# A change to a kernel

A Trainium2 kernel in raw Bass. Each change is traced through the code before it is run; then its result is given, and at the end why.

## The inputs

From the reference program:

~~~python
kernel_name = 'mk_gnn_preln_d2_gnn_r8_c24c81'
~~~

The reference program's inputs, by name, type and shape:

~~~text
x: float32 [12500, 16]
src: int32 [400000]
dst: int32 [400000]
edge_weight: float32 [400000]
L0_gnn_W1: float32 [64, 32]
L0_gnn_b1: float32 [64]
L0_gnn_W2: float32 [16, 64]
L0_gnn_b2: float32 [16]
L1_gnn_w0: float32 [16, 128]
L1_gnn_b0: float32 [128]
L1_gnn_w1: float32 [128, 128]
L1_gnn_b1: float32 [128]
L1_gnn_w2: float32 [128, 128]
L1_gnn_b2: float32 [128]
L1_gnn_w3: float32 [128, 16]
L1_gnn_b3: float32 [16]
~~~

## The kernel

This version passes the check below. Parts that the changes do not touch are left out, as marked.

~~~python
from contextlib import ExitStack
import numpy as np
import concourse.bass as bass
from concourse import mybir
F32 = mybir.dt.float32
I32 = mybir.dt.int32
I16 = mybir.dt.int16
BF16 = mybir.dt.bfloat16
ALU = mybir.AluOpType
ACT = mybir.ActivationFunctionType
AX = mybir.AxisListType
P = 128
U = 8
BE = U * P
# ... lines 15 to 21 stand in the diff
    HID = w1.shape[0]
    NW = -(-N // P)
    NP = NW * P
    PADN = NP - 1
    LASTN = N - (NW - 1) * P
    NT = -(-E // (2 * BE)) * 2 * U
    NB = NT // U
# ... lines 29 to 36 left out
    with ExitStack() as ctx:
        def sb(name, shape, dt=F32):
            return ctx.enter_context(nc.sbuf_tensor(name, shape, dt))
        def sem(name):
            return ctx.enter_context(nc.semaphore(name))
        def dram(name, shape, dt=F32):
            return nc.dram_tensor(name, shape, dt, kind="Internal").ap()
# ... lines 44 to 46 left out
        tab_sheaf = dram("tab_sheaf", (NP, DT))
        tab_gcn = [dram("tab_gcn0", (NP, D)), dram("tab_gcn1", (NP, HID)),
# ... lines 49 to 58 stand in the diff
        srcI = sb("srcI", [P, CT], I32)
        big = sb("big", [P, NP])
        agg = sb("agg", [P, NW, D + 1])
# ... lines 62 to 72 stand in the diff
        rcnt = sb("rcnt", [1, 3, NBR])
        bmm = sb("bmm", [P, 2, 4])
        w1T = sb("w1T", [2 * D, P])
        w2T = sb("w2T", [P, 2 * D])
        wn1 = sb("wn1", [P, 2 * D])
        wn2 = sb("wn2", [D, P])
        b1c = sb("b1c", [P, 1])
        b2r = sb("b2r", [P, 2 * D])
# ... lines 81 to 127 stand in the diff
        nat_in = sem("nat_in")
        nat_f = sem("nat_f")
# ... lines 130 to 139 left out
        hist_end = sem("hist_end")
# ... lines 141 to 146 left out
        tab_out = [sem(f"tab_out{p}") for p in range(5)]
        ix_ready = [sem(f"ix_ready{p}") for p in range(5)]
# ... lines 149 to 154 stand in the diff
        rows_done = sem("rows_done")
        xt_ready = sem("xt_ready")
        xT_done = sem("xT_done")
        xT_copied = sem("xT_copied")
        hid_done = sem("hid_done")
        hid_copied = sem("hid_copied")
        uv_done = sem("uv_done")
        msg_ready = sem("msg_ready")
        sum_done = sem("sum_done")
        sum_copied = sem("sum_copied")
        pool_steps = sem("pool_steps")
        pe_steps = sem("pe_steps")
        dve_steps = sem("dve_steps")
# ... lines 168 to 186 left out
        def gview(p, h):
            flat = g[:, h].rearrange("p u f -> p (u f)")
            return flat[:, 0:U * GF[p]].rearrange("p (u f) -> p u f", f=GF[p])
        def window_sums(p):
            return wide if AF[p] == HID else agg[:, :, 0:AF[p]]
        def visits(eng, b):
            first = eng.value_load(rng[0:1, bass.ds(b, 1), 0:1], min_val=0, max_val=NB * NW - 1)
            end = eng.value_load(rng[0:1, bass.ds(b, 1), 1:2], min_val=1, max_val=NB * NW)
            shift = eng.value_load(rng[0:1, bass.ds(b, 1), 2:3], min_val=-NB * NW, max_val=NW - 1)
            return first, end, shift
        def window(w):
            return nc.s_assert_within(w, 0, NW - 1, skip_runtime_bounds_check_because=(
                "a body's visits go from the window of its least dst to that of its greatest"))
        def roots(act, k):
            v = (st[:, 1, :], st[:, 2, :], st[:, 2, :], st[:, 1, :])[k]
            act.wait_ge(need_root, k + 1)
            act.activation(v, v, ACT.Sqrt).then_inc(root_done, 1)
# ... lines 204 to 209 stand in the diff
                to = to.rearrange("t (c p) -> t c p", p=P)
                sp.dma_start(to[:, 0:FC, :], t[0:FC * P * P].rearrange("(c t p) -> t c p", c=FC, p=P)).then_inc(nat_in, 16)
                sp.dma_start(to[0:LASTT, FC, :], t[FC * P * P:E].rearrange("(t p) -> t p", p=P)).then_inc(nat_in, 16)
            sp.dma_start(xin[:, 0:NW - 1, :], rows(x[0:(NW - 1) * P], D)).then_inc(x_in, 16)
            sp.dma_start(xin[0:LASTN, NW - 1, :], x[(NW - 1) * P:N]).then_inc(x_in, 16)
            sp.dma_start(wn1[0:H0, 0:2 * D], W1).then_inc(wt_in, 16)
            sp.dma_start(wn1[H0:P, 0:D], W1[:, D:2 * D]).then_inc(wt_in, 16)
            sp.dma_start(wn1[H0:P, D:2 * D], W1[:, 0:D]).then_inc(wt_in, 16)
            sp.dma_start(wn2[:, 0:H0], W2).then_inc(wt_in, 16)
            sp.dma_start(wn2[:, H0:P], W2).then_inc(wt_in, 16)
            sp.dma_start(b1c[0:H0, :], b1.rearrange("(h o) -> h o", o=1)).then_inc(consts_dma, 16)
            sp.dma_start(b1c[H0:P, :], b1.rearrange("(h o) -> h o", o=1)).then_inc(consts_dma, 16)
            sp.dma_start(b2r[:, 0:D], b2.partition_broadcast(P)).then_inc(consts_dma, 16)
            sp.dma_start(b2r[:, D:2 * D], b2.partition_broadcast(P)).then_inc(consts_dma, 16)
# ... lines 224 to 227 left out
            sp.dma_start(c3r[:], c3.partition_broadcast(P)).then_inc(consts_dma, 16)
            sp.wait_ge(nat_f, 1)
            for a, t in ((0, src_flat), (1, dst_flat)):
                sp.dma_start(t.rearrange("(c t p) -> t c p", c=CH, p=P),
                             nat[a].rearrange("t (c p) -> t c p", p=P)).then_inc(flat_out, 16)
            sp.wait_ge(flat_out, 32)
            sp.wait_ge(turned_out, 3 * -(-CH // 4))
            sp.dma_start(bodies, dst_flat.rearrange("(r e) -> r e", e=4 * BE)).then_inc(bodies_in, 16)
# ... lines 236 to 240 left out
            sp.dma_start(rows(tab_sheaf, DT), hn[:]).then_inc(tab_out[0], 16)
            def row_loads(b, h):
                for to, t in ((drow[h], dst_flat), (srow[h], src_flat)):
# ... lines 244 to 258 stand in the diff
            for p in range(1, 5):
                sp.wait_ge(tab_ready[p], 1)
                sp.dma_start(rows(tables[p], GF[p]), window_sums(p)).then_inc(tab_out[p], 16)
            sp.wait_ge(y_ready, 1)
            sp.dma_start(rows(out[0:(NW - 1) * P], D), y[:, 0:NW - 1, :]).then_inc(stored, 16)
            sp.dma_start(out[(NW - 1) * P:N], y[0:LASTN, NW - 1, :]).then_inc(stored, 16)
# ... lines 265 to 282 stand in the diff
                                            bass.IndirectOffsetOnAxis(ap=ix[:, h, u:u + 1], axis=0)
                                            ).then_inc(gathered[p][h], 16)
            pool.wait_ge(zeroed, 1)
            for q in range(Q):
# ... lines 287 to 301 stand in the diff
                        pool.sem_inc(pool_steps, 1)
                        pool.indirect_dma_start(acc_src[u % Q],
# ... lines 304 to 309 stand in the diff
                    for h in range(2):
                        b = 2 * i + h
                        pool.wait_ge(ix_ready[p], b + 1)
                        pool.sem_inc(pool_steps, 1)
# ... lines 314 to 322 stand in the diff
                if k >= 2:
# ... lines 324 to 395 stand in the diff
                        for j in range(NU):
                            mm = pe.matmul(bank[3 + j // 4][:, (j % 4) * P:(j % 4 + 1) * P], wg[0][:],
                                           zT[0:D, j, :], start=True, stop=True)
                        mm.then_inc(zH_done[k], 1)
                    pe.wait_ge(zR_copied[k], s + 1)
                    fout = HID if k < 2 else D
                    for j in range(NU):
                        mm = pe.matmul(bank[5 + j // 4][:, (j % 4) * P:(j % 4) * P + fout], zR[:, j, :],
                                       wg[k + 1][:], start=True, stop=True)
                    mm.then_inc(zW_done[k], 1)
            for p in range(1, 5):
                with pe.Fori(0, NB // 2) as i:
                    for h in range(2):
                        b = 2 * i + h
                        first, end, shift = visits(pe, b)
                        pe.wait_ge(gathered[p][h], 16 * U * (i + 1))
# ... lines 412 to 418 stand in the diff
                act.wait_ge(turned, k + 1)
                to = (srcT, dstT, whT)[a][:, c * P:(c + n) * P]
                if a == 2:
                    act.mul(to, bank[1 + k % 2][:, 0:n * P], 0.5).then_inc(turned_out, 1)
                else:
# ... lines 424 to 446 stand in the diff
                for s in range(NW // NU):
                    act.wait_ge(zT_done[k], s + 1)
                    for t in range(-(-NU // 4)):
                        n = min(4, NU - 4 * t)
                        if k == 0:
                            last = act.copy(zT[0:D, 4 * t:4 * t + n, :].rearrange("p u f -> p (u f)"),
# ... lines 453 to 456 left out
                    if k == 0:
                        last.then_inc(zT_copied[k], 1)
# ... lines 459 to 463 left out
                    last.then_inc(zR_copied[k], 1)
        @block.vector
        def _(dve):
            for a in range(2):
                dve.memset(nat[a].bitcast(I32)[:, FC * P:CT], PADN)
            dve.memset(nat[2][:, FC * P:CT], 0.0)
            dve.memset(xin[:], 0.0)
            dve.drain().then_inc(pads_set, 1)
# ... lines 472 to 477 stand in the diff
                last = dve.tensor_copy(nat[a], nat[a].bitcast(I32))
            last.then_inc(nat_f, 1)
            dve.wait_ge(wt_turned, 1)
            dve.tensor_copy(w1T[:], bank[7][0:2 * D, 0:P])
            dve.memset(w2T[:], 0.0)
# ... lines 483 to 535 left out
            for a, t in enumerate((srcT, dstT)):
# ... lines 537 to 540 left out
                dve.tensor_copy(digit[2 * a + 1], digit_i[1])
                dve.drain()
                dve.tensor_scalar(digit_i[1], digit_i[0], P - 1, None, ALU.bitwise_and)
# ... lines 544 to 556 stand in the diff
            dve.tensor_scalar(st[:, 2, :], bank[0][:, 0:NW], 1e-5, None, ALU.max)
            root(st[:, 2, :], 1)
# ... lines 559 to 564 stand in the diff
            next_indices(0, 0, 0)
            next_indices(0, 1, 1)
            v4 = prod.rearrange("p (u k f) -> p u k f", k=7, f=D)
# ... lines 568 to 661 stand in the diff
            dve.drain()
            dve.tensor_tensor(sc[0], sc[0], sc[2], ALU.add)
            dve.drain()
            dve.tensor_tensor(sc[0], sc[0], agg[:, :, 0:D], ALU.add)
# ... lines 666 to 684 left out
            t0 = agg[:, :, 0:D]
            dve.tensor_tensor(t0, xin[:], dinv2[:].unsqueeze(2).to_broadcast([P, NW, D]), ALU.mult)
            dve.drain().then_inc(tab_ready[1], 1)
            def scaled(s, p, n, f):
# ... lines 689 to 694 stand in the diff
                with dve.Fori(0, NB // 2) as i:
                    for h in range(2):
                        b = 2 * i + h
                        first, end, shift = visits(dve, b)
# ... lines 699 to 708 stand in the diff
                            dve.drain()
                        next_indices(p, b + 2, h)
# ... lines 711 to 713 left out
                fin, fout = AF[p], AF[p + 1]
                nxt = window_sums(p + 1)
                for s in range(NW // NU):
                    n = s * NU
                    dve.tensor_tensor(z[:, :, 0:fin], ws[:, n:n + NU, :],
                                      dinv[:, n:n + NU].unsqueeze(2).to_broadcast([P, NU, fin]),
                                      ALU.mult).then_inc(z_ready[k], 1)
# ... lines 721 to 736 left out
def kernel(**inputs):
    import numpy as _np
    import concourse.bacc as _bacc
    from concourse import mybir as _mybir
    from concourse.bass_utils import run_bass_kernel_spmd as _run
    nc = _bacc.Bacc("TRN2", target_bir_lowering=False, num_devices=1)
    arrays, args = {}, []
    for name in _INS:
# ... lines 745 to 750 stand in the diff
    return r.results[0]["out_0"]
~~~

## The check

Each version is built for the chip and then run in the instruction-level simulator with its race detector on. The run must end, and the outputs must be finite and agree with the reference within bounds. A version can fail by a data race, a semaphore race, a deadlock, NaN or inf, wrong values, a read of memory that it has not written, or a refusal by the build. The simulator fills memory that was never written with NaN and refuses most reads of bytes that still belong to an earlier tile.

## Change 1, to the kernel above

~~~diff
--- before.py
+++ after.py
@@ -15,7 +15,24 @@
 Q = 4
 FILL = 32
 NREG = 3
-def build(nc, x, src, dst, edge_weight, W1, b1, W2, b2, w0, c0, w1, c1, w2, c2, w3, c3, out):
+def constants(NW):
+    part = np.arange(P)
+    group = np.arange(P // 16)
+    f = np.concatenate([
+        np.eye(P),
+        part[:, None] + P * np.arange(NW)[None],
+        np.broadcast_to(P * np.arange(NW), (P, NW)),
+        np.where(group < part[:, None] // 16, 2.0 ** 20, group == part[:, None] // 16),
+        2.0 ** (1 - part[:, None] % 16),
+        P * NW + part[:, None],
+        np.ones((P, 1)),
+    ], 1).astype(np.float32)
+    b = np.concatenate([
+        (group == part[:, None] // 16) * 2.0 ** -(part[:, None] % 16),
+        np.broadcast_to(np.repeat(part, U), (P, P * U)),
+    ], 1)
+    return f, b
+def build(nc, x, src, dst, edge_weight, W1, b1, W2, b2, w0, c0, w1, c1, w2, c2, w3, c3, const_f, const_b, out):
     N, D = x.shape
     E = src.shape[0]
     H0 = W1.shape[0]
@@ -49,10 +66,21 @@
                    dram("tab_gcn2", (NP, HID)), dram("tab_gcn3", (NP, D))]
         acc_src = [dram(f"acc_src{q}", (NP + P, D)) for q in range(Q)]
         iota = sb("iota", [P, NP], I16)
-        nodeid = sb("nodeid", [P, NW])
-        ident = sb("ident", [P, P])
-        later = sb("later", [P, P])
-        trash = sb("trash", [P, 1])
+        cf = sb("cf", list(const_f.shape))
+        cb = sb("cb", list(const_b.shape), BF16)
+        k = [0]
+        def column(n):
+            k[0] += n
+            return cf[:, k[0] - n:k[0]]
+        ident = column(P)
+        nodeid = column(NW)
+        winbase = column(NW)
+        bit_w = column(P // 16)
+        bit_t = column(1)
+        trash = column(1)
+        one = column(1)
+        bits = cb[:, 0:P // 16]
+        digits = cb[:, P // 16:].rearrange("p (n u) -> p n u", u=U)
         srcT = sb("srcT", [P, CT])
         dstT = sb("dstT", [P, CT])
         whT = sb("whT", [P, CT])
@@ -62,11 +90,13 @@
         xin = sb("xin", [P, NW, D])
         y = sb("y", [P, NW, D])
         hn = sb("hn", [P, NW, DT])
+        hn3 = sb("hn3", [P, 3, NW, D + 1], BF16)
         g = sb("g", [P, 2, U, HID])
         oh = sb("oh", [P, U, P])
         ix = sb("ix", [P, 2, U], I32)
         six = sb("six", [P, 2, U], I32)
         sums = sb("sums", [P, 2, U, D])
+        cb_zero = sb("cb_zero", [P, U * (D + 1)], BF16)
         rng = sb("rng", [1, NBR, NREG], I32)
         rrow = sb("rrow", [1, 2, NBR])
         rint = sb("rint", [1, 2, NBR], I32)
@@ -81,47 +111,54 @@
         wg = [sb("wg0", [D, HID]), sb("wg1", [HID, HID]), sb("wg2", [HID, HID]), sb("wg3", [HID, D])]
         cg = [sb(f"cg{k}", [HID, 1]) for k in range(3)]
         c3r = sb("c3r", [P, D])
-        xt = sb("xt", [P, U, 2 * D + 1])
+        xt = sb("xt", [P, 2, U, 2 * D + 2])
         st = sb("st", [P, 4, NW])
         dinv = sb("dinv", [P, NW])
         dinv2 = sb("dinv2", [P, NW])
         sm = sb("sm", [P, 8, U, 2])
         dots = sb("dots", [P, U, 7])
+        bitsum = sb("bitsum", [P, U, P // 16])
         nat = [big[:, a * CT:(a + 1) * CT] for a in range(3)]
         bodies = big[0:NBR // 4, 0:4 * BE]
         NTH = NT // 2
         digit = [big[:, a * NTH:(a + 1) * NTH].bitcast(BF16) for a in range(4)]
         digit_i = [big[:, 4 * NTH + a * NT:4 * NTH + (a + 1) * NT].bitcast(I32) for a in range(2)]
-        hist = [g[:, a].rearrange("p u f -> p (u f)").bitcast(BF16)[:, 0:U * (P + NW)] for a in range(2)]
+        hist = [g[:, a].rearrange("p u f -> p (u f)").bitcast(BF16)[:, 0:U * (P + NW)].rearrange(
+            "p (n u) -> p n u", u=U) for a in range(2)]
         off = [0]
         def carve(n):
             off[0] += n
             return big[:, off[0] - n:off[0]]
         drow = [carve(BE) for _ in range(2)]
         srow = [carve(BE) for _ in range(2)]
-        ohT = carve(BE)
-        eq = carve(BE)
-        eqm = carve(BE)
+        ohT = carve(BE // 2).bitcast(BF16)
+        ohs = carve(BE // 2).bitcast(BF16).rearrange("p (n u) -> p n u", u=U)
+        dif = carve(BE)
+        eq = [carve(BE // 2).bitcast(BF16) for _ in range(2)]
         hid = carve(BE)
         xT = carve(BE)
         prod = carve(U * 7 * D)
         uv = carve(U * 2 * D)
         q1 = carve(U * 2 * D)
         q2 = carve(U * 2 * D)
-        msg_d = carve(U * (D + 1)).rearrange("p (u f) -> p u f", f=D + 1)
-        msg_s = carve(U * D).rearrange("p (u f) -> p u f", f=D)
+        MF = 2 * D + 1
+        msg = carve(U * MF).rearrange("p (u f) -> p u f", f=MF)
+        left = carve(U * MF).rearrange("p (u f) -> p u f", f=MF)
+        msg3 = carve(3 * U * MF // 2).bitcast(BF16).rearrange("p (k u f) -> p k u f", k=3, f=MF)
+        drel = carve(U // 2).bitcast(BF16)
         assert off[0] <= NP
         sc = [big[:, k * NW * D:(k + 1) * NW * D].rearrange("p (w f) -> p w f", f=D) for k in range(Q)]
+        agg_rest = big[:, NP - NW * (D + 1):NP].rearrange("p (w f) -> p w f", f=D + 1)
         wide = big[:].rearrange("p (w f) -> p w f", f=HID)
         NU = 7 if NW % 7 == 0 else 2
-        z = sb("z", [P, NU, HID])
-        zT = sb("zT", [P, NU, P])
-        zR = sb("zR", [P, NU, P])
-        assert NW % NU == 0
+        z, zT = g[:, 0, 0:NU, :], g[:, 1, 0:NU, :]
+        zR = oh[:, 0:NU, :]
+        assert NW % NU == 0 and NU <= U
         bank = [ctx.enter_context(nc.psum_tensor(f"bank{k}", [P, 512], F32)) for k in range(8)]
         pT = [bank[1], bank[2]]
         pH = [bank[3], bank[4]]
         consts_dma = sem("consts_dma")
+        iota_made = sem("iota_made")
         x_in = sem("x_in")
         iota_done = sem("iota_done")
         pads_set = sem("pads_set")
@@ -149,6 +186,13 @@
         gathered = [[sem(f"gathered{p}_{h}") for h in range(2)] for p in range(5)]
         oh_ready = [sem(f"oh_ready{p}") for p in range(5)]
         agg_done = [sem(f"agg_done{p}") for p in range(5)]
+        ohs_ready = sem("ohs_ready")
+        parts_ready = sem("parts_ready")
+        xd_full = sem("xd_full")
+        uv_taken = sem("uv_taken")
+        eq_ready = sem("eq_ready")
+        six_ready = sem("six_ready")
+        srows_done = sem("srows_done")
         row_in = [sem("row_in0"), sem("row_in1")]
         ohT_ready = sem("ohT_ready")
         xd_done = sem("xd_done")
@@ -204,6 +248,8 @@
         block = ctx.enter_context(nc.Block())
         @block.sync
         def _(sp):
+            sp.dma_start(cf[:], const_f).then_inc(iota_done, 16)
+            sp.dma_start(cb[:], const_b).then_inc(iota_done, 16)
             sp.wait_ge(pads_set, 1)
             for a, t in enumerate((src, dst, edge_weight)):
                 to = nat[a] if a == 2 else nat[a].bitcast(I32)
@@ -244,15 +290,19 @@
                     sp.dma_start(to, t[bass.ds(b * BE, BE)].partition_broadcast(P)).then_inc(row_in[h], 16)
             row_loads(0, 0)
             row_loads(1, 1)
+            sp.wait_ge(rows_done, 1)
+            sp.wait_ge(srows_done, 1)
+            row_loads(2, 0)
             with sp.Fori(0, NB // 2) as i:
                 for h in range(2):
                     b = 2 * i + h
-                    sp.wait_ge(rows_done, b + 1)
-                    row_loads(b + 2, h)
+                    sp.wait_ge(rows_done, b + 2)
+                    sp.wait_ge(srows_done, b + 2)
+                    row_loads(b + 3, 1 - h)
             for q in range(Q):
                 sp.wait_ge(scattered[q], FILL + 16 * (U // Q) * NB)
-            for h in range(2):
-                sp.wait_ge(row_in[h], 32 * (NB // 2 + 1))
+            for h, n in ((0, NB // 2 + 2), (1, NB // 2 + 1)):
+                sp.wait_ge(row_in[h], 32 * n)
             sp.wait_ge(agg_done[0], 1)
             for q in range(Q):
                 sp.dma_start(sc[q], rows(acc_src[q][0:NP], D)).then_inc(acc_in, 16)
@@ -265,18 +315,7 @@
             sp.wait_ge(stored, 32)
         @block.gpsimd
         def _(pool):
-            pool.iota(iota[:], [[1, NP]], base=0, channel_multiplier=0).then_inc(iota_done, 1)
-            pool.iota(nodeid[:], [[P, NW]], base=0, channel_multiplier=1,
-                      allow_small_or_imprecise_dtypes=True).then_inc(iota_done, 1)
-            pool.iota(trash[:], [[0, 1]], base=NP, channel_multiplier=1,
-                      allow_small_or_imprecise_dtypes=True).then_inc(iota_done, 1)
-            pool.memset(ident[:], 0.0).then_inc(iota_done, 1)
-            pool.memset(later[:], 0.0).then_inc(iota_done, 1)
-            pool.wait_ge(iota_done, 5)
-            pool.affine_select(out=ident[:], in_=ident[:], compare_op=ALU.not_equal, fill=1.0, base=0,
-                               pattern=[[-1, P]], channel_multiplier=1).then_inc(iota_done, 1)
-            pool.affine_select(out=later[:], in_=later[:], compare_op=ALU.is_ge, fill=1.0, base=0,
-                               pattern=[[1, P]], channel_multiplier=-1).then_inc(iota_done, 1)
+            pool.iota(iota[:], [[1, NP]], base=0, channel_multiplier=0).then_inc(iota_made, 1)
             def gather(p, h):
                 for u in range(U):
                     pool.indirect_dma_start(gview(p, h)[:, u, :], None, tables[p],
@@ -287,15 +326,16 @@
                 pool.dma_start(rows(acc_src[q][0:NP], D), y[:]).then_inc(scattered[q], 16)
                 pool.dma_start(acc_src[q][NP:NP + P], y[:, 0, :]).then_inc(scattered[q], 16)
             pool.wait_ge(tab_out[0], 16)
-            pool.wait_ge(ix_ready[0], 1)
-            gather(0, 0)
+            for h in range(2):
+                pool.wait_ge(ix_ready[0], h + 1)
+                gather(0, h)
             with pool.Fori(0, NB // 2) as i:
                 for h in range(2):
                     b = 2 * i + h
-                    pool.wait_ge(ix_ready[0], b + 2)
+                    pool.wait_ge(ix_ready[0], b + 3)
                     pool.sem_inc(pool_steps, 1)
-                    gather(0, 1 - h)
-                    pool.wait_ge(sum_copied, b + 2)
+                    gather(0, h)
+                    pool.wait_ge(six_ready, b + 1)
                     pool.sem_inc(pool_steps, 1)
                     for u in range(U):
                         pool.wait_ge(scattered[u % Q], FILL + 16 * ((U // Q) * b + u // Q))
@@ -304,6 +344,8 @@
                                                 bass.IndirectOffsetOnAxis(ap=six[:, h, u:u + 1], axis=0),
                                                 sums[:, h, u, :], None, compute_op=ALU.add
                                                 ).then_inc(scattered[u % Q], 16)
+            for h in range(2):
+                pool.wait_ge(gathered[0][h], 16 * U * (NB // 2 + 1))
             for p in range(1, 5):
                 pool.wait_ge(tab_out[p], 16)
                 with pool.Fori(0, NB // 2) as i:
@@ -314,9 +356,9 @@
                         gather(p, h)
         @block.tensor
         def _(pe):
-            pe.wait_ge(iota_done, 7)
+            pe.wait_ge(iota_done, 32)
             pe.wait_ge(wt_in, 80)
-            pe.transpose(bank[7][0:2 * D, 0:P], wn1[:], ident[:])
+            pe.transpose(bank[7][0:2 * D, 0:P], wn1[:], ident)
             pe.transpose(bank[7][:, P:P + D], wn2[:], ident[0:D, 0:D]).then_inc(wt_turned, 1)
             pe.wait_ge(nat_f, 1)
             for k, (a, c, n) in enumerate(turn_groups()):
@@ -324,72 +366,101 @@
                     pe.wait_ge(turned_out, k - 1)
                 for j in range(n):
                     mm = pe.transpose(bank[1 + k % 2][:, j * P:(j + 1) * P],
-                                      nat[a][:, (c + j) * P:(c + j + 1) * P], ident[:])
+                                      nat[a][:, (c + j) * P:(c + j + 1) * P], ident)
                 mm.then_inc(turned, 1)
             pe.wait_ge(zeroed, 1)
-            pe.matmul(bank[0][:, 0:NW], ident[:], y[:, 0:NW, 0], start=True, stop=False)
+            pe.matmul(bank[0][:, 0:NW], ident, y[:, 0:NW, 0], start=True, stop=False)
             for a in range(2):
                 pe.sem_inc(hist_mm[a], 1)
             with pe.Fori(0, NB) as b:
                 for a in range(2):
                     pe.wait_ge(hist_oh[a], b + 1)
-                    lo = hist[a][:, 0:U * P].rearrange("p (u n) -> p u n", n=P)
-                    hi = hist[a][:, U * P:].rearrange("p (u n) -> p u n", n=NW)
+                    lo, hi = hist[a][:, 0:P], hist[a][:, P:]
                     for u in range(U):
-                        mm = pe.matmul(bank[0][:, 0:NW], lo[:, u, :], hi[:, u, :], start=False, stop=False)
+                        mm = pe.matmul(bank[0][:, 0:NW], lo[:, :, u], hi[:, :, u], start=False, stop=False)
                     mm.then_inc(hist_mm[a], 1)
-            pe.matmul(bank[0][:, 0:NW], ident[:], y[:, 0:NW, 0], start=False, stop=True).then_inc(hist_end, 1)
+            pe.matmul(bank[0][:, 0:NW], ident, y[:, 0:NW, 0], start=False, stop=True).then_inc(hist_end, 1)
             def sum_at_dst(p, rhs, first, end):
                 with pe.Fori(first, end) as v:
-                    pe.wait_ge(oh_ready[p], v + 1)
                     for u in range(U):
+                        pe.wait_ge(oh_ready[p], U * v + u + 1)
                         mm = pe.matmul(bank[0][:, 0:AF[p]], oh[:, u, :], rhs[:, u, :],
                                        start=(u == 0), stop=(u == U - 1))
                     mm.then_inc(agg_done[p], 1)
             pe.wait_ge(consts_dma, 16 * 12)
             pe.wait_ge(rng_done, 1)
-            xtf = xt[:]
+            zero = cb_zero[:]
+            def rows_of_dst(b, first, end):
+                out = bank[5][:, 0:U * (D + 1)]
+                pe.matmul(out, zero[:, 0:P], zero, start=True, stop=False)
+                with pe.Fori(first, end) as v:
+                    w = window(v + shift_of[0])
+                    pe.wait_ge(ohT_ready, v + 1)
+                    for u in range(U):
+                        for k in range(3):
+                            mm = pe.matmul(bank[5][:, u * (D + 1):(u + 1) * (D + 1)], ohT[:, u * P:(u + 1) * P],
+                                           hn3[:, k, bass.ds(w, 1), :], start=False, stop=False)
+                    mm.then_inc(xd_done, 1)
+                pe.matmul(out, zero[:, 0:P], zero, start=False, stop=True).then_inc(xd_full, 1)
+            def front(b, h, first, end):
+                rows_of_dst(b, first, end)
+                pe.wait_ge(xt_ready, b + 1)
+                for k in range(2):
+                    for u in range(4 * k, 4 * k + 4):
+                        mm = pe.transpose(pT[k][0:2 * D, (u % 4) * P:(u % 4 + 1) * P],
+                                          xt[:, h, u, 0:2 * D], ident)
+                    mm.then_inc(xT_done, 1)
+                for k in range(2):
+                    pe.wait_ge(xT_copied, 2 * b + k + 1)
+                    pe.matmul(pH[k][:], w1T[:], xT[0:2 * D, k * 512:(k + 1) * 512],
+                              start=True, stop=True).then_inc(hid_done, 1)
+                pe.wait_ge(uv_taken, b + 1)
+                for k in range(2):
+                    pe.wait_ge(hid_copied, 2 * b + k + 1)
+                    for u in range(4 * k, 4 * k + 4):
+                        o = (h * U + u) * 2 * D
+                        mm = pe.matmul(bank[6][:, o:o + 2 * D], hid[:, u * P:(u + 1) * P],
+                                       w2T[:], start=True, stop=True)
+                mm.then_inc(uv_done, 1)
+            def back(b, h, first, end):
+                pe.wait_ge(eq_ready, b + 1)
+                pe.wait_ge(msg_ready, b + 1)
+                pe.wait_ge(sum_copied, b + 1)
+                for u in range(U):
+                    o = u * (D + P // 16)
+                    e = eq[h][:, u * P:(u + 1) * P]
+                    for k in range(3):
+                        pe.matmul(bank[7][:, o:o + D], e, msg3[:, k, u, D + 1:], start=(k == 0), stop=(k == 2))
+                    mm = pe.matmul(bank[7][:, o + D:o + D + P // 16], e, bits, start=True, stop=True)
+                mm.then_inc(sum_done, 1)
+                with pe.Fori(first, end) as v:
+                    pe.wait_ge(ohs_ready, v + 1)
+                    for u in range(U):
+                        for k in range(3):
+                            mm = pe.matmul(bank[0][:, 0:D + 1], ohs[:, :, u], msg3[:, k, u, 0:D + 1],
+                                           start=(u == 0 and k == 0), stop=(u == U - 1 and k == 2))
+                    mm.then_inc(agg_done[0], 1)
+            shift_of = [None]
+            pe.wait_ge(parts_ready, 1)
+            pe.sem_inc(xd_done, 1)
+            pe.sem_inc(uv_taken, 1)
+            first, end, shift_of[0] = visits(pe, 0)
+            front(0, 0, first, end)
             with pe.Fori(0, NB // 2) as i:
+                first, end, _ = visits(pe, 2 * i)
                 for h in range(2):
                     b = 2 * i + h
-                    first, end, shift = visits(pe, b)
-                    with pe.Fori(first, end) as v:
-                        w = window(v + shift)
-                        pe.wait_ge(ohT_ready, v + 1)
-                        for u in range(U):
-                            mm = pe.matmul(bank[5][:, u * (D + 1):(u + 1) * (D + 1)], ohT[:, u * P:(u + 1) * P],
-                                           hn[:, bass.ds(w, 1), 0:D + 1], start=True, stop=True)
-                        mm.then_inc(xd_done, 1)
-                    pe.wait_ge(xt_ready, b + 1)
-                    for k in range(2):
-                        for u in range(4 * k, 4 * k + 4):
-                            mm = pe.transpose(pT[k][0:2 * D, (u % 4) * P:(u % 4 + 1) * P],
-                                              xtf[:, u, 0:2 * D], ident[:])
-                        mm.then_inc(xT_done, 1)
-                    for k in range(2):
-                        pe.wait_ge(xT_copied, 2 * b + k + 1)
-                        pe.matmul(pH[k][:], w1T[:], xT[0:2 * D, k * 512:(k + 1) * 512],
-                                  start=True, stop=True).then_inc(hid_done, 1)
-                    for k in range(2):
-                        pe.wait_ge(hid_copied, 2 * b + k + 1)
-                        for u in range(4 * k, 4 * k + 4):
-                            mm = pe.matmul(bank[6][:, u * 2 * D:(u + 1) * 2 * D], hid[:, u * P:(u + 1) * P],
-                                           w2T[:], start=True, stop=True)
-                    mm.then_inc(uv_done, 1)
-                    pe.wait_ge(msg_ready, b + 1)
-                    pe.wait_ge(sum_copied, b + 1)
-                    for u in range(U):
-                        mm = pe.matmul(bank[7][:, u * D:(u + 1) * D], eq[:, u * P:(u + 1) * P],
-                                       msg_s[:, u, :], start=True, stop=True)
-                    mm.then_inc(sum_done, 1)
-                    sum_at_dst(0, msg_d, first, end)
-            def between(k, wait_first):
+                    first1, end1, shift_of[0] = visits(pe, b + 1)
+                    front(b + 1, 1 - h, first1, end1)
+                    back(b, h, first, end)
+                    first, end = first1, end1
+            def between(k):
                 for s in range(NW // NU):
                     fin = D if k == 0 else HID
                     pe.wait_ge(z_ready[k], s + 1)
                     for j in range(NU):
                         mm = pe.transpose(bank[1 + j // 4][0:fin, (j % 4) * P:(j % 4 + 1) * P],
-                                          z[:, j, 0:fin], ident[:])
+                                          z[:, j, 0:fin], ident)
                     mm.then_inc(zT_done[k], 1)
                     if k == 0:
                         pe.wait_ge(zT_copied[k], s + 1)
@@ -412,7 +483,7 @@
                         pe.sem_inc(pe_steps, 1)
                         sum_at_dst(p, gview(p, h), first, end)
                 if p < 4:
-                    between(p - 1, p)
+                    between(p - 1)
         @block.scalar
         def _(act):
             for k, (a, c, n) in enumerate(turn_groups()):
@@ -424,23 +495,33 @@
                     act.copy(to, bank[1 + k % 2][:, 0:n * P]).then_inc(turned_out, 1)
             roots(act, 0)
             roots(act, 1)
+            def front(b, h, i):
+                for k in range(2):
+                    act.wait_ge(xT_done, 2 * b + k + 1)
+                    act.copy(xT[0:2 * D, k * 512:(k + 1) * 512], pT[k][0:2 * D, :]).then_inc(xT_copied, 1)
+                for k in range(2):
+                    act.wait_ge(hid_done, 2 * b + k + 1)
+                    act.activation(hid[:, k * 512:(k + 1) * 512], pH[k][:], ACT.Relu,
+                                   bias=b1c[:, 0:1]).then_inc(hid_copied, 1)
+                act.wait_ge(row_in[h], 32 * i)
+                for u in range(U):
+                    act.activation(dif[:, u * P:(u + 1) * P], srow[h][:, u * P:(u + 1) * P], ACT.Square,
+                                   bias=srcT[:, bass.ds(b * U + u, 1)], scale=-1.0)
+                act.drain().then_inc(srows_done, 1)
+                act.activation(eq[h], dif, ACT.Relu, bias=one, scale=-1.0).then_inc(eq_ready, 1)
             act.wait_ge(consts_dma, 16 * 12)
+            act.wait_ge(iota_done, 32)
             act.sem_inc(sum_copied, 1)
+            front(0, 0, 1)
             with act.Fori(0, NB // 2) as i:
                 for h in range(2):
                     b = 2 * i + h
-                    for k in range(2):
-                        act.wait_ge(xT_done, 2 * b + k + 1)
-                        act.copy(xT[0:2 * D, k * 512:(k + 1) * 512], pT[k][0:2 * D, :]).then_inc(xT_copied, 1)
-                    for k in range(2):
-                        act.wait_ge(hid_done, 2 * b + k + 1)
-                        act.activation(hid[:, k * 512:(k + 1) * 512], pH[k][:], ACT.Relu,
-                                       bias=b1c[:, 0:1]).then_inc(hid_copied, 1)
+                    front(b + 1, 1 - h, i + 1 + h)
                     act.wait_ge(sum_done, b + 1)
                     for q in range(Q):
                         act.wait_ge(scattered[q], FILL + 16 * (U // Q) * b)
-                    act.copy(sums[:, h].rearrange("p u f -> p (u f)"),
-                             bank[7][:, 0:U * D]).then_inc(sum_copied, 1)
+                    act.copy(sums[:, h], bank[7][:, 0:U * (D + P // 16)].rearrange(
+                        "p (u f) -> p u f", u=U)[:, :, 0:D]).then_inc(sum_copied, 1)
             roots(act, 2)
             roots(act, 3)
             for k in range(3):
@@ -472,6 +553,7 @@
             dve.memset(y[:], 0.0)
             dve.memset(agg[:], 0.0)
             dve.memset(hn[:], 0.0)
+            dve.memset(cb_zero[:], 0.0)
             dve.drain().then_inc(zeroed, 1)
             dve.wait_ge(nat_in, 96)
             for a in range(2):
@@ -544,13 +626,13 @@
                 dve.drain()
                 dve.tensor_copy(digit[2 * a], digit_i[1])
                 dve.drain()
+            dve.wait_ge(iota_done, 32)
             with dve.Fori(0, NB) as b:
                 for a in range(2):
                     dve.wait_ge(hist_mm[a], b + 1)
-                    for k, n, o in ((0, P, 0), (1, NW, U * P)):
-                        d = digit[2 * a + k][:, bass.ds(b * U, U)].unsqueeze(2).to_broadcast([P, U, n])
-                        to = hist[a][:, o:o + U * n].rearrange("p (u n) -> p u n", n=n)
-                        last = dve.tensor_tensor(to, iota[:, 0:n].unsqueeze(1).to_broadcast([P, U, n]), d, ALU.is_equal)
+                    for k, n, o in ((0, P, 0), (1, NW, P)):
+                        d = digit[2 * a + k][:, bass.ds(b * U, U)].unsqueeze(1).to_broadcast([P, n, U])
+                        last = dve.tensor_tensor(hist[a][:, o:o + n], digits[:, 0:n], d, ALU.is_equal)
                     last.then_inc(hist_oh[a], 1)
             dve.wait_ge(hist_end, 1)
             dis = hn[:, :, D]
@@ -559,6 +641,16 @@
             dve.tensor_copy(dis, st[:, 2, :])
             dve.memset(agg[:], 0.0)
             dve.drain().then_inc(tab_ready[0], 1)
+            def three_parts(to, t, rest):
+                dve.tensor_copy(to(0), t)
+                dve.drain()
+                dve.tensor_tensor(rest, t, to(0), ALU.subtract)
+                dve.drain()
+                dve.tensor_copy(to(1), rest)
+                dve.drain()
+                dve.tensor_tensor(to(2), rest, to(1), ALU.subtract)
+            three_parts(lambda k: hn3[:, k], hn[:, :, 0:D + 1], agg_rest)
+            dve.drain().then_inc(parts_ready, 1)
             def next_indices(p, b, h):
                 dve.tensor_copy(ix[:, h, :], srcI[:, bass.ds(b * U, U)]).then_inc(ix_ready[p], 1)
             dve.wait_ge(consts_dma, 16 * 12)
@@ -568,94 +660,113 @@
             uv4 = uv.rearrange("p (u s f) -> p u s f", s=2, f=D)
             q14 = q1.rearrange("p (u s f) -> p u s f", s=2, f=D)
             q24 = q2.rearrange("p (u s f) -> p u s f", s=2, f=D)
+            msg_d, msg_s = msg[:, :, 0:D + 1], msg[:, :, D + 1:]
+            def dst_columns(b, h, i, first, end, shift):
+                dve.wait_ge(row_in[h], 32 * i)
+                dve.sem_inc(dve_steps, 1)
+                with dve.Fori(first, end) as v:
+                    w = window(v + shift)
+                    dve.wait_ge(xd_done, v + 1)
+                    dve.tensor_scalar(ohT, drow[h], nodeid[:, bass.ds(w, 1)], None,
+                                      ALU.is_equal).then_inc(ohT_ready, 1)
+                dve.drain().then_inc(rows_done, 1)
+            def both_ends(b, h, i):
+                dve.wait_ge(gathered[0][h], 16 * U * i)
+                gv = gview(0, h)
+                dve.tensor_copy(xt[:, h, :, 0:D], gv[:, :, 0:D])
+                dve.tensor_copy(xt[:, h, :, 2 * D + 1], gv[:, :, D])
+                dve.wait_ge(xd_full, b + 1)
+                dve.tensor_copy(xt[:, h, :, D:2 * D + 1],
+                                bank[5][:, 0:U * (D + 1)].rearrange("p (u f) -> p u f", f=D + 1))
+                dve.drain().then_inc(xt_ready, 1)
+                next_indices(0, b + 2, h)
+            def messages(b, h):
+                dve.wait_ge(uv_done, b + 1)
+                dve.tensor_tensor(uv.rearrange("p (u f) -> p u f", f=2 * D),
+                                  bank[6][:, h * U * 2 * D:(h + 1) * U * 2 * D].rearrange("p (u f) -> p u f", f=2 * D),
+                                  b2r[:].unsqueeze(1).to_broadcast([P, U, 2 * D]), ALU.add).then_inc(uv_taken, 1)
+                dve.drain()
+                xs, xd = xt[:, h, :, 0:D], xt[:, h, :, D:2 * D]
+                uu, vv = uv4[:, :, 0, :], uv4[:, :, 1, :]
+                x2 = xt[:, h, :, 0:2 * D].rearrange("p u (s f) -> p u s f", f=D)
+                dve.tensor_tensor(v4[:, :, 0:2, :], uv4, uv4, ALU.mult)
+                dve.tensor_tensor(v4[:, :, 2:4, :], uv4, x2, ALU.mult)
+                dve.tensor_tensor(v4[:, :, 4, :], vv, xs, ALU.mult)
+                dve.tensor_tensor(v4[:, :, 5, :], uu, xd, ALU.mult)
+                dve.tensor_tensor(v4[:, :, 6, :], uu, vv, ALU.mult)
+                dve.drain()
+                dve.tensor_reduce(dots[:], v4, AX.X, ALU.add)
+                dve.drain()
+                r, t1, t2, t3 = sm[:, 0], sm[:, 1], sm[:, 2], sm[:, 3]
+                dve.tensor_scalar(r, dots[:, :, 0:2], 1e-24, -0.5, ALU.max, ALU.mult)
+                dve.drain()
+                dve.reciprocal(r, r)
+                dve.drain()
+                dve.tensor_tensor(t1, dots[:, :, 2:4], r, ALU.mult)
+                dve.drain()
+                dve.tensor_tensor(t2, t1, dots[:, :, 6:7].to_broadcast([P, U, 2]), ALU.mult)
+                dve.drain()
+                dve.tensor_tensor(t2, t2, dots[:, :, 4:6], ALU.add)
+                dve.drain()
+                dve.tensor_tensor(t3[:, :, 0], t2[:, :, 1], r[:, :, 0], ALU.mult)
+                dve.tensor_tensor(t3[:, :, 1], t2[:, :, 0], r[:, :, 1], ALU.mult)
+                dve.drain()
+                dve.tensor_tensor(q14, uv4, t1.unsqueeze(3).to_broadcast([P, U, 2, D]), ALU.mult)
+                dve.tensor_tensor(q24, uv4, t3.unsqueeze(3).to_broadcast([P, U, 2, D]), ALU.mult)
+                dve.drain()
+                dve.tensor_tensor(msg_d[:, :, 0:D], q14[:, :, 0, :], q24[:, :, 1, :], ALU.add)
+                dve.tensor_tensor(msg_s, q14[:, :, 1, :], q24[:, :, 0, :], ALU.add)
+                dve.drain()
+                dve.tensor_tensor(msg_d[:, :, 0:D], msg_d[:, :, 0:D], xs, ALU.add)
+                dve.tensor_tensor(msg_s, msg_s, xd, ALU.add)
+                dve.drain()
+                dve.tensor_tensor(msg_d[:, :, 0:D], msg_d[:, :, 0:D],
+                                  xt[:, h, :, 2 * D + 1:2 * D + 2].to_broadcast([P, U, D]), ALU.mult)
+                dve.tensor_tensor(msg_s, msg_s, xt[:, h, :, 2 * D:2 * D + 1].to_broadcast([P, U, D]), ALU.mult)
+                dve.tensor_copy(msg_d[:, :, D], whT[:, bass.ds(b * U, U)])
+                dve.drain()
+                three_parts(lambda k: msg3[:, k], msg, left)
+                dve.drain().then_inc(msg_ready, 1)
+            def sums_at_dst(b, first, end, shift):
+                with dve.Fori(first, end) as v:
+                    w = window(v + shift)
+                    dve.tensor_scalar(drel, dstT[:, bass.ds(b * U, U)], winbase[:, bass.ds(w, 1)], None, ALU.subtract)
+                    dve.drain()
+                    dve.tensor_tensor(ohs, digits, drel.unsqueeze(1).to_broadcast([P, P, U]),
+                                      ALU.is_equal).then_inc(ohs_ready, 1)
+                    dve.wait_ge(agg_done[0], v + 1)
+                    to = agg[:, bass.ds(w, 1), :].rearrange("p w f -> p (w f)")
+                    dve.tensor_tensor(to, bank[0][:, 0:D + 1], to, ALU.add)
+                    dve.drain()
+            def scatter_rows(b, h):
+                dve.wait_ge(sum_copied, b + 2)
+                s8 = srcT[:, bass.ds(b * U, U)]
+                rep, tgt = sm[:, 6, :, 0], sm[:, 6, :, 1]
+                dve.tensor_tensor(bitsum[:], bank[7][:, 0:U * (D + P // 16)].rearrange(
+                    "p (u f) -> p u f", u=U)[:, :, D:], bit_w.unsqueeze(1).to_broadcast([P, U, P // 16]), ALU.mult)
+                dve.tensor_scalar(tgt, s8, trash, -1.0, ALU.subtract, ALU.mult)
+                dve.drain()
+                dve.tensor_reduce(rep, bitsum[:], AX.X, ALU.add)
+                dve.drain()
+                dve.tensor_scalar(rep, rep, bit_t, None, ALU.is_ge)
+                dve.drain()
+                dve.tensor_tensor(tgt, tgt, rep, ALU.mult)
+                dve.drain()
+                dve.tensor_tensor(six[:, h, :], tgt, s8, ALU.add).then_inc(six_ready, 1)
+            first, end, shift = visits(dve, 0)
+            dst_columns(0, 0, 1, first, end, shift)
+            both_ends(0, 0, 1)
             with dve.Fori(0, NB // 2) as i:
+                first, end, shift = visits(dve, 2 * i)
                 for h in range(2):
                     b = 2 * i + h
-                    first, end, shift = visits(dve, b)
-                    dve.memset(xt[:, :, D:2 * D + 1], 0.0)
-                    dve.wait_ge(row_in[h], 32 * (i + 1))
-                    dve.sem_inc(dve_steps, 1)
-                    with dve.Fori(first, end) as v:
-                        w = window(v + shift)
-                        dve.tensor_scalar(ohT, drow[h], nodeid[:, bass.ds(w, 1)], None,
-                                          ALU.is_equal).then_inc(ohT_ready, 1)
-                        dve.wait_ge(xd_done, v + 1)
-                        dve.tensor_tensor(xt[:, :, D:2 * D + 1],
-                                          bank[5][:, 0:U * (D + 1)].rearrange("p (u f) -> p u f", f=D + 1),
-                                          xt[:, :, D:2 * D + 1], ALU.add)
-                        dve.drain()
-                    dve.wait_ge(gathered[0][h], 16 * U * (i + 1))
-                    gv = gview(0, h)
-                    dve.tensor_copy(xt[:, :, 0:D], gv[:, :, 0:D]).then_inc(xt_ready, 1)
-                    e3 = eq.rearrange("p (u n) -> p u n", n=P)
-                    m3 = eqm.rearrange("p (u n) -> p u n", n=P)
-                    s8 = srcT[:, bass.ds(b * U, U)]
-                    dve.tensor_tensor(e3, srow[h].rearrange("p (u n) -> p u n", n=P),
-                                      s8.unsqueeze(2).to_broadcast([P, U, P]), ALU.is_equal)
-                    dve.drain().then_inc(rows_done, 1)
-                    dve.tensor_tensor(m3, e3, later[:].unsqueeze(1).to_broadcast([P, U, P]), ALU.mult)
-                    dve.drain()
-                    rep, tgt = sm[:, 6, :, 0], sm[:, 6, :, 1]
-                    dve.tensor_reduce(rep, m3, AX.X, ALU.max)
-                    dve.tensor_scalar(tgt, s8, trash[:, 0:1], -1.0, ALU.subtract, ALU.mult)
-                    dve.drain()
-                    dve.tensor_tensor(tgt, tgt, rep, ALU.mult)
-                    dve.drain()
-                    dve.tensor_tensor(six[:, h, :], tgt, s8, ALU.add)
-                    dve.wait_ge(uv_done, b + 1)
-                    dve.tensor_tensor(uv.rearrange("p (u f) -> p u f", f=2 * D),
-                                      bank[6][:, 0:U * 2 * D].rearrange("p (u f) -> p u f", f=2 * D),
-                                      b2r[:].unsqueeze(1).to_broadcast([P, U, 2 * D]), ALU.add)
-                    dve.drain()
-                    xs, xd = xt[:, :, 0:D], xt[:, :, D:2 * D]
-                    uu, vv = uv4[:, :, 0, :], uv4[:, :, 1, :]
-                    x2 = xt[:, :, 0:2 * D].rearrange("p u (s f) -> p u s f", f=D)
-                    dve.tensor_tensor(v4[:, :, 0:2, :], uv4, uv4, ALU.mult)
-                    dve.tensor_tensor(v4[:, :, 2:4, :], uv4, x2, ALU.mult)
-                    dve.tensor_tensor(v4[:, :, 4, :], vv, xs, ALU.mult)
-                    dve.tensor_tensor(v4[:, :, 5, :], uu, xd, ALU.mult)
-                    dve.tensor_tensor(v4[:, :, 6, :], uu, vv, ALU.mult)
-                    dve.drain()
-                    dve.tensor_reduce(dots[:], v4, AX.X, ALU.add)
-                    dve.drain()
-                    r, t1, t2, t3 = sm[:, 0], sm[:, 1], sm[:, 2], sm[:, 3]
-                    dve.tensor_scalar(r, dots[:, :, 0:2], 1e-24, -0.5, ALU.max, ALU.mult)
-                    dve.drain()
-                    dve.reciprocal(r, r)
-                    dve.drain()
-                    dve.tensor_tensor(t1, dots[:, :, 2:4], r, ALU.mult)
-                    dve.drain()
-                    dve.tensor_tensor(t2, t1, dots[:, :, 6:7].to_broadcast([P, U, 2]), ALU.mult)
-                    dve.drain()
-                    dve.tensor_tensor(t2, t2, dots[:, :, 4:6], ALU.add)
-                    dve.drain()
-                    dve.tensor_tensor(t3[:, :, 0], t2[:, :, 1], r[:, :, 0], ALU.mult)
-                    dve.tensor_tensor(t3[:, :, 1], t2[:, :, 0], r[:, :, 1], ALU.mult)
-                    dve.drain()
-                    dve.tensor_tensor(q14, uv4, t1.unsqueeze(3).to_broadcast([P, U, 2, D]), ALU.mult)
-                    dve.tensor_tensor(q24, uv4, t3.unsqueeze(3).to_broadcast([P, U, 2, D]), ALU.mult)
-                    dve.drain()
-                    dve.tensor_tensor(msg_d[:, :, 0:D], q14[:, :, 0, :], q24[:, :, 1, :], ALU.add)
-                    dve.tensor_tensor(msg_s, q14[:, :, 1, :], q24[:, :, 0, :], ALU.add)
-                    dve.drain()
-                    dve.tensor_tensor(msg_d[:, :, 0:D], msg_d[:, :, 0:D], xs, ALU.add)
-                    dve.tensor_tensor(msg_s, msg_s, xd, ALU.add)
-                    dve.drain()
-                    dve.tensor_tensor(msg_d[:, :, 0:D], msg_d[:, :, 0:D],
-                                      gv[:, :, D:D + 1].to_broadcast([P, U, D]), ALU.mult)
-                    dve.tensor_tensor(msg_s, msg_s, xt[:, :, 2 * D:2 * D + 1].to_broadcast([P, U, D]), ALU.mult)
-                    dve.tensor_copy(msg_d[:, :, D], whT[:, bass.ds(b * U, U)])
-                    dve.drain().then_inc(msg_ready, 1)
-                    next_indices(0, b + 2, h)
-                    d8 = dstT[:, bass.ds(b * U, U)].unsqueeze(2).to_broadcast([P, U, P])
-                    with dve.Fori(first, end) as v:
-                        w = window(v + shift)
-                        dve.tensor_tensor(oh[:], iota[:, bass.ds(w * P, P)].unsqueeze(1).to_broadcast([P, U, P]),
-                                          d8, ALU.is_equal).then_inc(oh_ready[0], 1)
-                        dve.wait_ge(agg_done[0], v + 1)
-                        to = agg[:, bass.ds(w, 1), :].rearrange("p w f -> p (w f)")
-                        dve.tensor_tensor(to, bank[0][:, 0:D + 1], to, ALU.add)
-                        dve.drain()
+                    nxt = visits(dve, b + 1)
+                    dst_columns(b + 1, 1 - h, i + 1 + h, *nxt)
+                    both_ends(b + 1, 1 - h, i + 1 + h)
+                    messages(b, h)
+                    sums_at_dst(b, first, end, shift)
+                    scatter_rows(b, h)
+                    first, end, shift = nxt
             dve.wait_ge(acc_in, 16 * Q)
             dve.tensor_tensor(sc[0], sc[0], sc[1], ALU.add)
             dve.tensor_tensor(sc[2], sc[2], sc[3], ALU.add)
@@ -689,6 +800,8 @@
                 return dinv[:, n:n + NU].unsqueeze(2).to_broadcast([P, NU, f])
             for p in range(1, 5):
                 ws = window_sums(p)
+                if p == 1:
+                    dve.wait_ge(iota_made, 1)
                 next_indices(p, 0, 0)
                 next_indices(p, 1, 1)
                 dve.wait_ge(tab_out[p], 16)
@@ -699,10 +812,9 @@
                         with dve.Fori(first, end) as v:
                             w = window(v + shift)
                             for u in range(U):
-                                one = dve.tensor_scalar(oh[:, u, :], iota[:, bass.ds(w * P, P)],
-                                                        dstT[:, bass.ds(b * U + u, 1)], whT[:, bass.ds(b * U + u, 1)],
-                                                        ALU.is_equal, ALU.mult)
-                            one.then_inc(oh_ready[p], 1)
+                                dve.tensor_scalar(oh[:, u, :], iota[:, bass.ds(w * P, P)],
+                                                  dstT[:, bass.ds(b * U + u, 1)], whT[:, bass.ds(b * U + u, 1)],
+                                                  ALU.is_equal, ALU.mult).then_inc(oh_ready[p], 1)
                             dve.wait_ge(agg_done[p], v + 1)
                             to = ws[:, bass.ds(w, 1), :].rearrange("p w f -> p (w f)")
                             dve.tensor_tensor(to, bank[0][:, 0:AF[p]], to, ALU.add)
@@ -745,6 +857,11 @@
         a = _np.ascontiguousarray(inputs[name])
         arrays[f"in_{name}"] = a
         args.append(nc.dram_tensor(f"in_{name}", a.shape, _mybir.dt.from_np(a.dtype), kind="ExternalInput").ap())
+    import ml_dtypes as _ml
+    for name, a in zip(("const_f", "const_b"), constants(-(-inputs["x"].shape[0] // P))):
+        a = a.astype(_ml.bfloat16) if name == "const_b" else a
+        arrays[name] = a
+        args.append(nc.dram_tensor(name, a.shape, _mybir.dt.from_np(a.dtype), kind="ExternalInput").ap())
     out = nc.dram_tensor("out_0", inputs["x"].shape, _mybir.dt.float32, kind="ExternalOutput").ap()
     build(nc, *args, out)
     r = _run(nc, [arrays], core_ids=[0])
~~~

### Trace

1. Hunks in order.
 - `constants` builds `const_f` (eye, nodeid, winbase, bit_w, bit_t, trash, one) and `const_b` (bits, digits); `build` takes both.
 - SBUF: `cf`, `cb`, `hn3`, `cb_zero`, `bitsum` are added; `xt` gets two slots; `nodeid`, `ident`, `later`, `trash` leave.
 - `big` is carved again (`ohT`, `ohs`, `eq` in bf16, `dif`, `msg`, `left`, `msg3`, `drel`); `agg_rest` is its tail; `z`, `zT` alias `g`, `zR` aliases `oh`.
 - New semaphores: `iota_made`, `ohs_ready`, `parts_ready`, `xd_full`, `uv_taken`, `eq_ready`, `six_ready`, `srows_done`.
 - SP: constant loads, rows three ahead. Pool: gathers two ahead, scatter on `six_ready`.
 - PE: `front(b+1)` before `back(b)`, banks 5, 6, 7, 0. ACT: `front` makes `eq`. DVE: the sheaf pass is split and pipelined; passes 1 to 4 signal each `u`.

2. Constants. The columns taken are P, NW, NW, 8, 1, 1, 1, in the order of the concatenation. Both loads add 16 to `iota_done`; PE, ACT and DVE wait for 32, the full count of both. `iota` itself is first read in pass 1, behind `iota_made`. `k = [0]` is only used by `column` at once; later `k` names are local to nested functions or comprehensions.

3. Histogram. `digits` holds n at [n, u], so `lo[:, :, u]` is a one-hot with stride U. Width U*(P+NW) is unchanged. DVE now waits for `iota_done` before reading `digits`.

4. Row loads. Slot 0 gets rows 0, 2, then row b+3 for odd b: NB/2+2 loads. Slot 1 gets row 1 and even b: NB/2+1. The closing waits match. Row b+3 replaces row b+1 after `rows_done` and `srows_done` reach b+2, so after both readers. `dst_columns(b+1, 1-h, i+1+h)`: b=0 wants 32 in slot 1, b=1 wants 64 in slot 0; both right.

5. Do the lookaheads run off the end? At b=NB-1 rows go to NB+2, `next_indices` to NB+2, visits to NB. That asks for NT+3U columns in CT where NT+2U sufficed. The line defining CT is left out. CT appears padded in whole groups of P columns (`CT` past `FC * P` is filled with PADN); the printed lines show no overrun. `first` is declared with max NB*NW-1; body NB, all PADN, has one visit, within it when visits are far fewer than NB*NW. Not settled by the printed lines, a residual risk.

6. Gathers. `ix_ready[0]` is 2 before the pass, 3 after `both_ends(0)`, and NB+3 at the end; Pool asks b+3, at most NB+2. Gather b+2 refills g slot h only after `both_ends(b)` copied it and drained; the degree column went to `xt[..., 2D+1]`, so `messages` no longer reads `g`. Each slot gets NB/2+1 gathers, the count Pool waits for afterwards. The last index tile read sits ahead of the last scatter in Pool's queue, and DVE passes `acc_in` behind that scatter.

7. Bank 5. The zero matmul starts the bank, later matmuls add with `start=False`, and DVE reads after `xd_full`. The Trainium skill's PSUM page says a first matmul clears bits for the whole bank and quadrants and later ones add where set; all 8*(D+1) columns were set by the zero matmul. The next body's zero matmul follows `xt_ready` b+1, a drain after the read. `zero[:, 0:P]` needs D at least 15; bank 6 needs 32D up to 512. The width D=16 fits both.

8. `ohT`: `xd_done` starts at 1, so visit v needs v matmul groups complete; no overwrite under PE. Is `uv_taken`, raised by PE and DVE, ambiguous? PE's increment precedes `uv_done`, which DVE awaits before its own. One order only.

9. Bank 6: `front(b+1)` writes after `uv_taken` reaches b+2, that is after `messages(b)` read it. Does that deadlock? `messages(b)` needs `uv_done` b+1, from the earlier front. DVE gets there after `both_ends(b+1)`, whose `xd_full` precedes PE's wait. ACT's front supplies `xT_copied` and `hid_copied` without needing DVE. It runs through.

10. Bank 7: ACT copies on `sum_done`, DVE reads on `sum_copied` b+2, and PE rewrites in `back(b+1)` after `msg_ready` b+2, which DVE raises after `scatter_rows(b)` in its order. ACT and DVE never read together. Each column group starts after the previous closed, so cleared bits harm nothing.

11. `eq[h]` for b+2 is written in ACT's iteration b+1, after `sum_done` b+1 was awaited. `six` and `sums`: ACT awaits scatters up to b-1 before raising `sum_copied`, and DVE follows. `msg3` and `ohs` are rewritten after `agg_done[0]`; bank 0 is reread by DVE and drained before the next `ohs_ready`.

12. Values. Relu(1-(s-s')²) is exactly 1 or 0 for integers. `three_parts` carries 24 bits in three bf16 pieces. `drel` rounds only past 256, never onto 0..127. Duplicates: in i's own group, itself and later edges sum below 2^(1-i%16), an earlier one reaches it; earlier groups give at least 2^5. So the first edge keeps its row, as scatter needs.

13. Aliases. `agg_rest` is DVE scratch before `parts_ready`; row slots occupy the first 4096 columns, below it. Could `sc` loads overwrite buffers of `front(NB)`? The last scatter waits for `six_ready` NB, behind ACT's and PE's last fronts, and both extra row loads are awaited. `z` over `g` is written after DVE's last `agg_done`, so all gathers of the pass are consumed; next gathers need `tab_out`. `zR` over `oh` follows `zT_done`, and oh is rewritten only in the next pass.

14. Passes 1 to 4: DVE raises `oh_ready` U times per visit and PE awaits U*v+u+1; bank 0's first matmul follows DVE's drain of the former visit.

15. Forecast: no ordering fault met. The riskiest new access is DVE reading bank 7 beside ACT and PE, closed by `dve.wait_ge(sum_copied, b + 2)` and PE's `pe.wait_ge(msg_ready, b + 1)`. The bounds of step 5 remain the doubt.

Verdict before the run: it passes the check (chance of passing: 77 in 100).

### Result

The version passed the check.

## Why change 1 passed

A near version failed with a data race:

~~~text
PsumBankConflict: PSUM bank conflict (core 0): PE WRITE(bank6) and the earlier DVE READ(bank6) both use PSUM bank 6, partitions 0-31, and nothing orders them: the earlier instruction is DVE instruction #1635 and engine PE is only synchronized with DVE instructions through #1633.
Prior Instruction I-3684 : DVE TensorTensor wait:S[uv_done]>=R[DVE_tmp_3592] out=[dt.float32@big_set+10112:[[12544, 128], [1, 256]]] in=[dt.float32@bank6_set:[[512, 128], [1, 256]], dt.float32@b2r_set:[[32, 128], [0, 8], [1, 32]]] op=AluOpType.add 
[cut]
~~~

From that version to this one:

~~~diff
--- before.py
+++ after.py
@@ -190,4 +190,5 @@
         parts_ready = sem("parts_ready")
         xd_full = sem("xd_full")
+        uv_taken = sem("uv_taken")
         eq_ready = sem("eq_ready")
         six_ready = sem("six_ready")
@@ -414,4 +415,5 @@
                     pe.matmul(pH[k][:], w1T[:], xT[0:2 * D, k * 512:(k + 1) * 512],
                               start=True, stop=True).then_inc(hid_done, 1)
+                pe.wait_ge(uv_taken, b + 1)
                 for k in range(2):
                     pe.wait_ge(hid_copied, 2 * b + k + 1)
@@ -442,4 +444,5 @@
             pe.wait_ge(parts_ready, 1)
             pe.sem_inc(xd_done, 1)
+            pe.sem_inc(uv_taken, 1)
             first, end, shift_of[0] = visits(pe, 0)
             front(0, 0, first, end)
@@ -682,5 +685,5 @@
                 dve.tensor_tensor(uv.rearrange("p (u f) -> p u f", f=2 * D),
                                   bank[6][:, h * U * 2 * D:(h + 1) * U * 2 * D].rearrange("p (u f) -> p u f", f=2 * D),
-                                  b2r[:].unsqueeze(1).to_broadcast([P, U, 2 * D]), ALU.add)
+                                  b2r[:].unsqueeze(1).to_broadcast([P, U, 2 * D]), ALU.add).then_inc(uv_taken, 1)
                 dve.drain()
                 xs, xd = xt[:, h, :, 0:D], xt[:, h, :, D:2 * D]
@@ -737,4 +740,5 @@
                     dve.drain()
             def scatter_rows(b, h):
+                dve.wait_ge(sum_copied, b + 2)
                 s8 = srcT[:, bass.ds(b * U, U)]
                 rep, tgt = sm[:, 6, :, 0], sm[:, 6, :, 1]
@@ -749,5 +753,4 @@
                 dve.tensor_tensor(tgt, tgt, rep, ALU.mult)
                 dve.drain()
-                dve.wait_ge(sum_copied, b + 2)
                 dve.tensor_tensor(six[:, h, :], tgt, s8, ALU.add).then_inc(six_ready, 1)
             first, end, shift = visits(dve, 0)
~~~

The easiest break is the software pipeline's PSUM reuse. PE runs `front(b+1)` before `back(b)`, while DVE calls `both_ends(b+1)` before `messages(b)`. PE's matmuls into bank 6 for body b+1 therefore follow only `xt_ready` and the ACT copies, neither of which waits for DVE's bank 6 read for body b. In the old kernel the next uv matmul came after `pe.wait_ge(msg_ready, b + 1)`.

The passing version has `pe.wait_ge(uv_taken, b + 1)`. PE seeds the count with 1 and `messages(b)` raises it to b+2, the value `front(b+1)` awaits.

The near version lacks those lines. Its message names the DVE add waiting on `uv_done`, with bank6 and b2r as inputs, against a PE write to bank6, PE being synchronized through #1633 but not #1635. The read covers 256 columns from the start, so h=0; body b+1 writes the other 256. Disjoint halves do not help: the PSUM page states that two engines collide per bank and quadrant, whatever the columns, and the checker reports the same.

The near version also read bank 7 in `scatter_rows` before `dve.wait_ge(sum_copied, b + 2)`. Its message does not name that pair; as a separate failure, not run.

On a chip. No chip run of this version is shown, and a pass in the simulator leaves that open.

The trace in hindsight. Step 9 decided the case: it closes bank 6 with `uv_taken` and checks that the wait does not deadlock. Step 10 closes bank 7 through `sum_copied` b+2 and `msg_ready` b+2; the near version differs on the placement of that wait too.

Step 5's doubt over NT+3U columns rested on the left-out CT line; the pass shows no overrun in the simulator. Step 7's D is 16, as the message's b2r pattern [1, 32] = 2D also shows, so 32D = 512 fills bank 6. Step 13's `zR` claim leans partly on left-out ACT lines, and step 6's closing remark on Pool queue order.

To carry over. When a pipelined change splits one PSUM bank into halves by body parity, check that the writer waits for the other engine's read of the previous half, since the hazard is per bank and quadrant, not per column.
